# A change to a kernel

A Trainium2 kernel in raw Bass. Each change is traced through the code before it is run; then its result is given, and at the end why.

## The inputs

From the reference program:

~~~python
kernel_name = 'mk_adj_preln_d4_adj_128_38d3dd'
~~~

The reference program's inputs, by name, type and shape:

~~~text
x: float32 [64, 256, 128]
adj: float32 [256, 256]
L0_gnn_b_lin: float32 [256]
L0_gnn_a: float32 [256]
L1_gnn_Wi: float32 [128, 128]
L1_gnn_bi: float32 [128]
L1_gnn_We: float32 [256, 1]
L1_gnn_be: float32 [1]
L1_gnn_Wn: float32 [256, 128]
L1_gnn_bn: float32 [128]
L1_gnn_Wm: float32 [256, 128]
L1_gnn_bm: float32 [128]
L2_gnn_q: float32 [128, 128]
L2_gnn_k: float32 [128, 128]
L2_gnn_v: float32 [128, 128]
L3_gnn_w3_w: float32 [128, 256]
L3_gnn_w3_b: float32 [128]
L3_gnn_u3_w: float32 [128, 128]
L3_gnn_u3_b: float32 [128]
L3_gnn_w4_w: float32 [128, 256]
L3_gnn_w4_b: float32 [128]
L3_gnn_w5_w: float32 [128, 256]
L3_gnn_w5_b: float32 [128]
L3_gnn_u5_w: float32 [128, 128]
L3_gnn_u5_b: float32 [128]
~~~

## The kernel

This version passes the check below. Parts that the changes do not touch are left out, as marked.

~~~python
from contextlib import ExitStack
import concourse.bass as bass
from concourse import mybir
F32 = mybir.dt.float32
ALU = mybir.AluOpType
ACT = mybir.ActivationFunctionType
AXIS = mybir.AxisListType
P = 128
N = 256
NB = N // P
E = 256
EC = E // P
NEG_SLOPE0 = 0.2
# ... lines 14 to 17 left out
GROUPS = 4
ROWS = P // GROUPS
LOTS_B = EC * ROWS
LOTS = 2 * LOTS_B
BLOCKS = GROUPS * NB
RING = 8
ROUNDS = LOTS // RING
LEAD = 3
POST = dict(score=5, exp=6, transpose=10, copy=11, aggregate=12, tanh=14, residual=15)
PRE = dict(stats=40, norm=43, transpose=46, copy=49, project=57, evacuate=61)
# ... lines 28 to 31 left out
LN3 = dict(stats=2, norm=5, transpose=9, copy=10)
L3_AT, L3_PERIOD = 12, 22
L3 = dict(message=0, copy=2, gates=4, reset=7, update=9, candidate=10, z_gate=12, tanh=13, state=15, transpose=18, back=20)
# ... lines 35 to 45 stand in the diff
    for half in (0, LOTS_B):
        put(vector, POST, half, score=7, transpose=1.5, residual=3.4)
# ... lines 48 to 56 stand in the diff
    put(scalar, L2, 0, copy=9.6, tanh=9.6, exp=9.5)
# ... lines 58 to 74 stand in the diff
        for at in (POST["score"], POST["transpose"], PRE["stats"]):
            spare[half + at] += 1
    for at in (LN1["stats"], LN2["stats"], LN3["stats"], L1["elu"], L1["recv_elu"], L2["residual"]):
        spare[at] += 1
    for s in range(STEPS):
# ... lines 80 to 85 stand in the diff
    PAIRS = BATCHES // 2
    x_rows = x.rearrange("b (r p) d -> b p r d", p=P)
    out_rows = out.rearrange("b (r p) d -> b p r d", p=P)
# ... lines 89 to 96 left out
        def at(self, per_turn, more):
            if self.it is None:
                return per_turn * self.m + more
            return self.it * per_turn + (2 * per_turn + more)
    def need(eng, sem, value):
        if isinstance(value, int) and value <= 0:
            return
        eng.wait_ge(sem, value)
# ... lines 105 to 111 left out
    with ExitStack() as ctx:
        def sb(name, shape):
            return ctx.enter_context(nc.sbuf_tensor(name, shape, F32))
        def bank(name):
            return ctx.enter_context(nc.psum_tensor(name, [P, 512], F32))
        def sem(name):
            return ctx.enter_context(nc.semaphore(name))
        ident = sb("ident", [P, P])
# ... lines 120 to 123 left out
        A = sb("A", [P, NB, N])
        AT = sb("AT", [P, NB, N])
        a_col = sb("a_col", [P, EC])
        a_lin = sb("a_lin", [P, EC])
# ... lines 128 to 135 stand in the diff
        Wi = sb("Wi", [P, P])
        We = sb("We", [P, 2])
        be = sb("be", [P, 1])
        We_tgt_wide = sb("We_tgt_wide", [P, P])
        Wn = sb("Wn", [P, 2, P])
        Wm = sb("Wm", [P, 2, P])
        bm_half = sb("bm_half", [1, P])
        cols = sb("cols", [P, 7])
        bias3 = sb("bias3", [P, 3])
        raw2 = sb("raw2", [P, 2, P])
        Wv = sb("Wv", [P, P])
# ... lines 147 to 151 left out
        qT, kT, u3T, u5T_half = (turned[:, n, :] for n in range(4))
        X0 = sb("X0", [P, 2, NB, P])
# ... lines 154 to 160 stand in the diff
        mv0 = sb("mv0", [P, NB, 2])
        var0 = sb("var0", [P, NB])
# ... lines 163 to 187 left out
        h1T = sb("h1T", [P, 2 * N])
        exp1 = sb("exp1", [P, 2 * N])
        xhT = sb("xhT", [P, 2 * N])
        xh = sb("xh", [P, 4, P])
        src_bias = sb("src_bias", [P, 4])
        edge = sb("edge", [P, 2, NB, N])
        aggT = sb("aggT", [P, 2 * N])
        selfT = sb("selfT", [P, 2 * N])
        exp1r = sb("exp1r", [P, 2 * N])
        recvT = sb("recvT", [P, 2 * N])
        h2T = sb("h2T", [P, 2 * N])
        YT = sb("YT", [P, 2 * N])
        HV = sb("HV", [P, 4, P + 1])
# ... lines 201 to 208 left out
        rh = sb("rh", [P, 2 * N])
        cand = sb("cand", [P, 2 * N])
# ... lines 211 to 217 stand in the diff
        gp_const, dve_const, pe_const = sem("gp_const"), sem("dve_const"), sem("pe_const")
# ... lines 219 to 228 stand in the diff
        ln_stats = [sem(f"ln{n}_stats") for n in (1, 2, 3)]
        ln_mv = [sem(f"ln{n}_mv") for n in (1, 2, 3)]
        ln_eps = [sem(f"ln{n}_eps") for n in (1, 2, 3)]
        ln_rstd = [sem(f"ln{n}_rstd") for n in (1, 2, 3)]
        ln_shift = [sem(f"ln{n}_shift") for n in (1, 2, 3)]
        h_ready = [sem(f"h{n}_ready") for n in (1, 2, 3)]
        hT_psum = [sem(f"h{n}T_psum") for n in (1, 2, 3)]
        hT_ready = [sem(f"h{n}T_ready") for n in (1, 2, 3)]
        xh_psum, xh_exp, xh_min, xhT_ready = (sem(n) for n in "xh_psum xh_exp xh_min xhT_ready".split())
        edge_psum, src_ready, xh_ready, edge_tanh, edge_ready = (sem(n) for n in "edge_psum src_ready xh_ready edge_tanh edge_ready".split())
        agg1_psum, aggT_ready, selfT_ready = (sem(n) for n in "agg1_psum aggT_ready selfT_ready".split())
        recv_psum, recv_exp, recv_min, recvT_ready = (sem(n) for n in "recv_psum recv_exp recv_min recvT_ready".split())
        out1_psum, x2_ready = sem("out1_psum"), sem("x2_ready")
        y_psum, yT_ready, hv_ready, logit_psum, tanh2_ready = (sem(n) for n in "y_psum yT_ready hv_ready logit_psum tanh2_ready".split())
        exp2_ready, weight2_ready, agg2_psum, inv2_ready, x3_ready = (sem(n) for n in "exp2_ready weight2_ready agg2_psum inv2_ready x3_ready".split())
        x3_held = sem("x3_held")
        m_psum, mT_ready, r_psum, tr_ready, rh_ready, z_psum, tz_ready = (sem(n) for n in "m_psum mT_ready r_psum tr_ready rh_ready z_psum tz_ready".split())
        cand_psum, cand_ready, diff_ready, gated_ready = (sem(n) for n in "cand_psum cand_ready diff_ready gated_ready".split())
        state_ready, state_psum, state_back = (sem(n) for n in "state_ready state_psum state_back".split())
        out_ready, out_stored = sem("out_ready"), sem("out_stored")
# ... lines 249 to 258 left out
        def _(sp):
            def load(dst, src, done=loaded_rest):
                sp.dma_start(dst, src, allow_slow_non_contiguous=True).then_inc(done, 16)
            sp.sem_inc(out_stored, 16)
# ... lines 263 to 303 left out
        def _(gp):
            gp.memset(ident[:], 0.0).then_inc(gp_const, 1)
# ... lines 306 to 311 stand in the diff
                gp.tensor_tensor(minus_mean_, mean, minus_one[:, 0:width], ALU.mult)
                gp.tensor_tensor(eps_var, var_, eps[:, 0:width], ALU.add).then_inc(sem_eps, 1)
                gp.wait_ge(sem_eps, value)
                gp.tensor_tensor(rstd_, eps_var, minus_half[:, 0:width], ALU.pow).then_inc(sem_rstd, 1)
                gp.wait_ge(sem_rstd, value)
                gp.tensor_tensor(shift_, minus_mean_, rstd_, ALU.mult).then_inc(sem_shift, 1)
            def pre(value):
                norm_factors(mv0[:, :, 0], mv0[:, :, 1], var0[:], rstd0[:], minus_mean0[:], shift0[:], NB,
                             pre_mv, pre_eps, pre_rstd, pre_shift, value)
# ... lines 321 to 330 stand in the diff
                        if t == ln["stats"] and runs:
                            norm(n, turn)
            run_turns(gp, body)
        @block.vector
        def _(dve):
            def constant(ins, step, done=dve_const):
                ins.then_inc(done, 1)
                dve.wait_ge(done, step)
            def setup_layer0():
                constant(dve.memset(a_window[:], 0.0), 2)
                dve.wait_ge(loaded, 16 * LOADS0)
                dve.tensor_scalar(a_window[:, :, ROWS - 1:ROWS], a_col[:].unsqueeze(2), 1.0 - NEG_SLOPE0, None, ALU.mult)
# ... lines 343 to 353 stand in the diff
                    dve.memset(ones[:], 1.0)
                    dve.memset(HV[:, :, P:P + 1], 1.0)
                    dve.tensor_copy(We_tgt_wide[:], We[:, 1:2].to_broadcast([P, P]))
# ... lines 357 to 363 left out
                if t == SETUP_REST["vector_turned"]:
                    dve.wait_ge(pe_rest_const, 1)
                    dve.tensor_copy(turned[:, 0:3], R1[:, 0:3 * P].rearrange("p (n k) -> p n k", n=3))
                    dve.tensor_scalar(turned[:, 3], R1[:, 3 * P:4 * P], 0.5, None, ALU.mult)
                    constant(dve.tensor_copy(W345[:], R0[:, 0:3 * P].rearrange("p (n k) -> p n k", n=3)), 5, dve_rest_const)
                    constant(dve.tensor_tensor(W345[:, 0], W345[:, 0], W345[:, 1], ALU.subtract), DVE_REST_TURNED, dve_rest_const)
# ... lines 370 to 422 stand in the diff
                                                        lin_i[:, y, r:r + 1], ALU.subtract, ALU.add)
                    last.then_inc(exp_bias_ready, 1)
# ... lines 425 to 431 stand in the diff
                    dve.wait_ge(tanh0_ready, value)
                    dve.scalar_tensor_tensor(X1[:, NB * y:NB * y + NB], tanh0[:], 0.5, X0[:, y], ALU.mult,
                                             ALU.add).then_inc(x1_ready, 1)
            def stats(t, ln, n, src, pair):
                if t == ln["stats"]:
# ... lines 437 to 443 stand in the diff
                        last = dve.bn_aggr(mv[:, n, r], st[:, n, r])
                    last.then_inc(ln_mv[n], 1)
# ... lines 446 to 452 stand in the diff
                pair = turn.at(1, 0)
                if t == LN1["stats"]:
# ... lines 455 to 461 stand in the diff
                if t == L1["mask"]:
                    dve.wait_ge(edge_tanh, pair)
                    for y in range(2):
                        last = dve.scalar_tensor_tensor(edge[:, y], edge[:, y], 1.0, maskT[:], ALU.add, ALU.mult)
                    last.then_inc(edge_ready, 1)
                if t == L1["agg_copy"]:
# ... lines 468 to 474 stand in the diff
                                      ALU.add).then_inc(x2_ready, 1)
            def layer2(t, turn):
# ... lines 477 to 480 left out
                if t == L2["mask"]:
                    dve.wait_ge(exp2_ready, pair)
                    dve.tensor_tensor(weight2[:], weight2[:], AT[:].unsqueeze(1).to_broadcast([P, 2, NB, N]),
# ... lines 484 to 497 stand in the diff
            def layer3(t, turn):
                pair = turn.at(1, -1)
                if t == LN3["stats"]:
# ... lines 501 to 505 left out
                for cols_, blocks_, _, gates, step, _ in layer3_parts(turn, s):
                    if p == L3["update"]:
                        dve.wait_ge(tr_ready, step)
                        dve.scalar_tensor_tensor(rh[:, cols_], tr[:, cols_], 1.0, h3T[:, cols_], ALU.add, ALU.mult).then_inc(rh_ready, 1)
# ... lines 510 to 521 stand in the diff
                    if p == L3["back"] and s == STEPS - 1:
                        dve.wait_ge(state_psum, step)
                        dve.wait_ge(out_stored, turn.at(32, -48))
                        dve.tensor_tensor(OUT[:, blocks_], rows(gates[:, cols_]), X3_held[:, blocks_], ALU.add).then_inc(out_ready, 1)
# ... lines 526 to 550 left out
        def _(act):
            def blocks(turn, t):
                y, p = divmod(t, LOTS_B)
                row, c = divmod(p, EC)
                place, rnd = t % RING, t // RING
# ... lines 556 to 566 stand in the diff
                    act.wait_ge(pre_shift, value)
                    for r in range(NB):
                        last = act.activation(H0[:, y, r], X0[:, y, r], ACT.Relu, bias=shift0[:, r:r + 1], scale=rstd0[:, r:r + 1])
                    last.then_inc(h0_ready, 1)
                if p == PRE["copy"]:
# ... lines 572 to 582 stand in the diff
                    for r in range(NB):
                        last = act.activation(prob[:, r], S[y][:, r * N:(r + 1) * N], ACT.Exp, bias=exp_bias[:, r:r + 1],
                                              accum_out=row_sum[:, r:r + 1])
                    last.then_inc(prob_ready, 1)
                if p == POST["copy"]:
                    act.wait_ge(probT_psum, value)
                    act.activation(probT[:], PB[:].rearrange("p (r i) -> p r i", r=NB), ACT.Copy).then_inc(probT_ready, 1)
                if p == POST["tanh"]:
                    act.wait_ge(attn_psum, value)
                    act.wait_ge(half_inv_ready, value)
# ... lines 593 to 601 left out
            def layer1(t, turn):
                pair = turn.at(1, 0)
                norm(t, LN1, 0, X1, h1, pair)
                if t == LN1["copy"]:
                    act.wait_ge(hT_psum[0], pair)
# ... lines 607 to 616 stand in the diff
                        for r in range(NB):
                            n = NB * y + r
                            last = act.activation(edge[:, y, r], S[1][:, y * N:(y + 1) * N], ACT.Tanh,
                                                  bias=src_bias[:, n:n + 1], scale=0.5)
# ... lines 621 to 643 stand in the diff
                if t == L2["exp"]:
                    act.wait_ge(tanh2_ready, pair)
                    act.activation(weight2[:], logit2[:], ACT.Exp, scale=LOGIT_BOUND2).then_inc(exp2_ready, 1)
            def layer3(t, turn):
                pair = turn.at(1, -1)
                norm(t, LN3, 2, X3_held, h3, pair)
                if t == LN3["copy"]:
                    act.wait_ge(hT_psum[2], pair)
                    act.activation(h3T[:], R0[:], ACT.Copy).then_inc(hT_ready[2], 1)
# ... lines 653 to 655 left out
                for cols_, blocks_, messages, gates, step, _ in layer3_parts(turn, s):
                    if p == L3["copy"]:
                        act.wait_ge(m_psum, step)
                        act.activation(mT[:, cols_], messages[:, cols_], ACT.Copy).then_inc(mT_ready, 1)
                    if p == L3["reset"]:
                        act.wait_ge(r_psum, step)
                        act.activation(tr[:, cols_], gates[:, cols_], ACT.Tanh, bias=bias3[:, 1:2], scale=0.5).then_inc(tr_ready, 1)
                    if p == L3["z_gate"]:
                        act.wait_ge(z_psum, step)
                        act.activation(tz[:, cols_], gates[:, cols_], ACT.Tanh, bias=bias3[:, 0:1], scale=0.5).then_inc(tz_ready, 1)
                    if p == L3["tanh"]:
                        act.wait_ge(cand_psum, step)
                        act.activation(cand[:, cols_], messages[:, cols_], ACT.Tanh, bias=bias3[:, 2:3]).then_inc(cand_ready, 1)
                    if p == L3["back"] and s < STEPS - 1:
                        act.wait_ge(state_psum, step)
                        act.activation(h3[:, blocks_], rows(gates[:, cols_]), ACT.Copy).then_inc(state_back, 1)
# ... lines 672 to 692 left out
        def _(pe):
            def mm(dst, lhsT, rhs, start=True, stop=True):
                return pe.matmul(dst, lhsT, rhs, start=start, stop=stop)
            def setup_layer0():
                pe.wait_ge(gp_const, 2)
                pe.wait_ge(loaded, 16 * LOADS0)
                for j in range(NB):
                    for i in range(NB):
# ... lines 701 to 711 stand in the diff
                    pe.wait_ge(loaded_rest, 16 * LOADS_REST)
                    for n, w in enumerate((raw2[:, 0], raw2[:, 1], rawu[:, 0], rawu[:, 1])):
                        pe.transpose(R1[:, n * P:(n + 1) * P], w, ident[:])
# ... lines 715 to 718 left out
                if t == SETUP_REST["product"]:
                    pe.wait_ge(dve_rest_const, DVE_REST_TURNED)
                    mm(R0[:, 0:P], qT, kT).then_inc(pe_rest_const, 1)
                if t == SETUP_REST["ready"]:
                    pe.wait_ge(dve_rest_const, DVE_REST_ALL)
            def lot(turn, t):
                y, p = divmod(t, LOTS_B)
                row, c = divmod(p, EC)
                place, rnd = t % RING, t // RING
                if p == 0:
                    need(pe, prob_ready, turn.at(2, y - 1))
                    if y == 0:
                        need(pe, x3_ready, turn.at(1, -1))
# ... lines 732 to 744 stand in the diff
                last.then_inc(freed[place], 1)
            def pre(p, y, value, bank_read=None):
                if p == PRE["transpose"]:
                    pe.wait_ge(h0_ready, value)
# ... lines 749 to 751 left out
                if p == PRE["project"]:
                    pe.wait_ge(h0T_ready, value)
                    if bank_read is not None:
# ... lines 755 to 764 stand in the diff
                    for j in range(NB):
                        for i in range(NB):
                            last = pe.transpose(PB[:, j * N + i * P:j * N + (i + 1) * P], prob[:, i, j * P:(j + 1) * P], ident[:])
                    last.then_inc(probT_psum, 1)
                if p == POST["aggregate"]:
                    pe.wait_ge(probT_ready, value)
# ... lines 771 to 774 left out
            def turn_blocks(n, bank_):
                for r in range(4):
                    last = pe.transpose(bank_[:, r * P:(r + 1) * P], (h1, h2, h3)[n][:, r], ident[:])
                last.then_inc(hT_psum[n], 1)
            def layer1(t, turn):
                pair = turn.at(1, 0)
                if t == LN1["transpose"]:
                    pe.wait_ge(h_ready[0], pair)
# ... lines 783 to 812 stand in the diff
                        mm(S[1][:, n * P:(n + 1) * P], ones[0:1, :], bm_half[:], True, False)
                        mm(S[1][:, n * P:(n + 1) * P], recvT[:, n * P:(n + 1) * P], Wm[:, 0], False, False)
                        last = mm(S[1][:, n * P:(n + 1) * P], xhT[:, n * P:(n + 1) * P], Wm[:, 1], False, True)
                    last.then_inc(out1_psum, 1)
            def layer2(t, turn):
# ... lines 818 to 842 stand in the diff
                                          HV[:, NB * y + r], r == 0, r == NB - 1)
                    last.then_inc(agg2_psum, 1)
            def layer3(t, turn):
# ... lines 846 to 852 left out
                for cols_, blocks_, messages, gates, step, back in layer3_parts(turn, s):
                    if p == L3["message"]:
                        if s == 0:
                            pe.wait_ge(hT_ready[2], pair)
# ... lines 857 to 862 left out
                    if p == L3["gates"]:
                        pe.wait_ge(mT_ready, step)
                        mm(gates[:, cols_], W345[:, 1], mT[:, cols_], True, False)
                        mm(gates[:, cols_], u3T, h3T[:, cols_], False, True).then_inc(r_psum, 1)
                        mm(messages[:, cols_], W345[:, 2], mT[:, cols_], True, False)
                    if p == L3["candidate"]:
                        pe.wait_ge(tr_ready, step)
                        pe.matmul(gates[:, cols_], W345[:, 0], mT[:, cols_], start=False, stop=True,
                                  skip_group_check=True).then_inc(z_psum, 1)
                        pe.wait_ge(rh_ready, step)
                        mm(messages[:, cols_], u5T_half, rh[:, cols_], False, True).then_inc(cand_psum, 1)
# ... lines 874 to 881 left out
            pe.wait_ge(dve_const, DVE_CONST_ALL)
# ... lines 883 to 907 left out
def kernel(**inputs):
# ... lines 909 to 913 left out
    for name in _INS:
        a = np.ascontiguousarray(inputs[name])
        arrays[f"in_{name}"] = a
        args.append(nc.dram_tensor(f"in_{name}", a.shape, mybir.dt.from_np(a.dtype), kind="ExternalInput").ap())
# ... lines 918 to 921 left out
~~~

## The check

Each version is built for the chip and then run in the instruction-level simulator with its race detector on. The run must end, and the outputs must be finite and agree with the reference within bounds. A version can fail by a data race, a semaphore race, a deadlock, NaN or inf, wrong values, a read of memory that it has not written, or a refusal by the build. The simulator fills memory that was never written with NaN and refuses most reads of bytes that still belong to an earlier tile.

## Change 1, to the kernel above

~~~diff
--- before.py
+++ after.py
@@ -35,11 +35,12 @@
 SRC_COLS = slice(2 * N - 4, 2 * N)
 LOADS0, LOADS_REST = 3, 21
 SETUP_REST = dict(vector_raw=12, transpose=14, vector_turned=20, product=24, vector_product=30, ready=34)
-DVE_CONST_A_LIN, DVE_CONST_ALL = 4, 7
+DVE_CONST_A_LIN, DVE_CONST_ALL = 4, 9
 DVE_REST_TURNED, DVE_REST_ALL = 6, 7
-VECTOR_BLOCK, SCALAR_BLOCK = 2.63, 3.62
+VECTOR_BLOCK, VECTOR_START, SCALAR_BLOCK, POOL_BLOCK = 2.67, 0.69, 3.57, 4.5
+LARGEST = 3.4028234e38
 def stage_costs():
-    vector, scalar = [0.0] * LOTS, [0.0] * LOTS
+    vector, scalar, pool = [0.0] * LOTS, [0.0] * LOTS, [0.0] * LOTS
     def put(costs, table, at, **stages):
         for name, cost in stages.items():
             costs[at + table[name]] += cost
@@ -48,9 +49,11 @@
         put(scalar, POST, half, exp=10, copy=4.8, tanh=5)
         put(vector, PRE, half, stats=5.5, evacuate=0.6)
         put(scalar, PRE, half, norm=5, copy=2.6, evacuate=12)
+        put(pool, PRE, half, stats=20)
     for ln in (LN1, LN2, LN3):
         put(vector, ln, 0, stats=11)
         put(scalar, ln, 0, norm=10, copy=4.8)
+        put(pool, ln, 0, stats=20)
     put(vector, L1, 0, elu=10, edge_copy=1.3, mask=12, agg_copy=6, recv_elu=10, residual=6)
     put(scalar, L1, 0, exp=5.7, edge_copy=4.8, tanh=14.2, agg_copy=4.8, recv_exp=5.7)
     put(vector, L2, 0, mask=11.4, residual=11.8)
@@ -58,17 +61,21 @@
     for s in range(STEPS):
         put(vector, L3, L3_AT + s * L3_PERIOD, update=6, state=18)
         put(scalar, L3, L3_AT + s * L3_PERIOD, copy=4.8, reset=5.7, z_gate=5.7, tanh=5.7, back=4.8 if s < STEPS - 1 else 0)
-    return vector, scalar
+    return vector, scalar, pool
 def share_blocks():
-    vector, scalar = stage_costs()
-    shares, v, s = [], 0.0, 0.0
+    vector, scalar, pool = stage_costs()
+    shares, v, s, q = [], 0.0, 0.0, 0.0
     for t in range(LOTS):
-        n = min(range(1, BLOCKS), key=lambda n: max(v + (BLOCKS - n) * VECTOR_BLOCK, s + n * SCALAR_BLOCK))
-        shares.append(n)
-        v += (BLOCKS - n) * VECTOR_BLOCK + vector[t]
-        s += n * SCALAR_BLOCK + scalar[t]
+        def ends(share):
+            d, g, a = share
+            return sorted((v + VECTOR_START * (1 + d % 2) + d * VECTOR_BLOCK, q + g * POOL_BLOCK, s + a * SCALAR_BLOCK), reverse=True)
+        d, g, a = min(((d, BLOCKS - d - a, a) for d in range(1, BLOCKS) for a in range(1, BLOCKS - d)), key=ends)
+        shares.append((d, g, a))
+        v += VECTOR_START * (1 + d % 2) + d * VECTOR_BLOCK + vector[t]
+        q += g * POOL_BLOCK + pool[t]
+        s += a * SCALAR_BLOCK + scalar[t]
     return shares
-ACT_BLOCKS = share_blocks()
+SHARES = share_blocks()
 def spare_blocks():
     spare = [0] * LOTS
     for half in (0, LOTS_B):
@@ -80,6 +87,29 @@
         spare[L3_AT + s * L3_PERIOD + L3["state"]] += 2
     return spare
 SPARE_BLOCKS = spare_blocks()
+def vector_pieces(t):
+    left, held = SHARES[t][0], []
+    for _ in range(SPARE_BLOCKS[t]):
+        if left >= 2:
+            size = 2 if left >= 4 and left % 2 == 0 else 1
+            held.insert(0, (left - size, left))
+            left -= size
+    first = [(0, left - left % 2)] if left > 1 else []
+    if left % 2:
+        first.append((left - 1, left))
+    return first + held, len(first)
+PIECES = [vector_pieces(t) for t in range(LOTS)]
+def group_half(n):
+    return divmod(n, NB)
+def node(t, n):
+    row = t % LOTS_B // EC
+    g, half = group_half(n)
+    return half * P + g * ROWS + row
+def scalar_runs(y, c, n):
+    mine = [n >= BLOCKS - SHARES[y * LOTS_B + row * EC + c][2] for row in range(ROWS)]
+    edges = [row for row in range(ROWS) if mine[row] and (row == 0 or not mine[row - 1])]
+    ends = [row + 1 for row in range(ROWS) if mine[row] and (row == ROWS - 1 or not mine[row + 1])]
+    return list(zip(edges, ends))
 def gnn_stack(nc, x, adj, L0_b, L0_a, L1_Wi, L1_bi, L1_We, L1_be, L1_Wn, L1_bn, L1_Wm, L1_bm, L2_q, L2_k, L2_v,
               L3_w3_w, L3_w3_b, L3_u3_w, L3_u3_b, L3_w4_w, L3_w4_b, L3_w5_w, L3_w5_b, L3_u5_w, L3_u5_b, out):
     BATCHES = x.shape[0]
@@ -128,8 +158,12 @@
         a_lin_wide = sb("a_lin_wide", [P, EC, P])
         a_window = sb("a_window", [P, EC, 2 * ROWS - 1])
         b0_col = sb("b0_col", [P, EC])
-        w_lin = sb("w_lin", [P, 3])
-        w2_lin_wide = sb("w2_lin_wide", [P, P])
+        AT_minus = sb("AT_minus", [P, N])
+        w_lin = sb("w_lin", [P, 4])
+        w_lin4 = sb("w_lin4", [P, 4])
+        w2_lin = sb("w2_lin", [P, 1])
+        by_max = sb("by_max", [P, EC, 2, NB, P])
+        lin_w = sb("lin_w", [P, 2, NB, P])
         A_bias = sb("A_bias", [P, NB, N])
         maskT = sb("maskT", [P, NB, N])
         maskT_tmp = sb("maskT_tmp", [P, NB, N])
@@ -154,7 +188,7 @@
         H0 = sb("H0", [P, 2, NB, P])
         H0T = sb("H0T", [P, 2, N])
         U = sb("U", [P, 2, EC, N])
-        V = sb("V", [P, 2, EC, N])
+        W = sb("W", [P, 2, EC, N])
         lin_i = sb("lin_i", [P, 2, NB])
         ring = sb("ring", [P, RING, GROUPS, NB * N])
         st0 = sb("st0", [P, NB, 6])
@@ -211,7 +245,7 @@
         diff = sb("diff", [P, 2 * N])
         gated = sb("gated", [P, 2 * N])
         S = [bank("S0"), bank("S1")]
-        V_bank = [bank("V0"), bank("V1")]
+        W_bank = [bank("W0"), bank("W1")]
         PA, PB = bank("PA"), bank("PB")
         R0, R1 = bank("R0"), bank("R1")
         loaded = sem("loaded")
@@ -219,10 +253,12 @@
         loaded_rest, dve_rest_const, pe_rest_const = sem("loaded_rest"), sem("dve_rest_const"), sem("pe_rest_const")
         by_dve = [sem(f"by_dve{n}") for n in range(RING)]
         by_act = [sem(f"by_act{n}") for n in range(RING)]
+        by_pool = [sem(f"by_pool{n}") for n in range(RING)]
+        mask_ones, mask_set, pool_begun = sem("mask_ones"), sem("mask_set"), sem("pool_begun")
         freed = [sem(f"freed{n}") for n in range(RING)]
         x_loaded, pre_stats, pre_mv, pre_eps, pre_rstd = (sem(n) for n in "x_loaded pre_stats pre_mv pre_eps pre_rstd".split())
         pre_shift, h0_ready, h0T_psum, h0T_ready = (sem(n) for n in "pre_shift h0_ready h0T_psum h0T_ready".split())
-        uv_psum, u_ready, v_ready = (sem(n) for n in "uv_psum u_ready v_ready".split())
+        uw_psum, u_ready, w_ready = (sem(n) for n in "uw_psum u_ready w_ready".split())
         max_ready, exp_bias_ready, prob_ready = (sem(n) for n in "max_ready exp_bias_ready prob_ready".split())
         probT_psum, probT_ready, inv_ready, half_inv_ready = (sem(n) for n in "probT_psum probT_ready inv_ready half_inv_ready".split())
         attn_psum, tanh0_ready, x1_ready = (sem(n) for n in "attn_psum tanh0_ready x1_ready".split())
@@ -306,6 +342,15 @@
             gp.wait_ge(gp_const, 1)
             gp.affine_select(out=ident[:], in_=ident[:], compare_op=ALU.not_equal, fill=1.0, base=0,
                              pattern=[[-1, P]], channel_multiplier=1).then_inc(gp_const, 1)
+            gp.memset(by_max[:], 1.0).then_inc(mask_ones, 1)
+            gp.wait_ge(mask_ones, 1)
+            for y in range(2):
+                for c in range(EC):
+                    for n in range(BLOCKS):
+                        g, half = group_half(n)
+                        for first, end in scalar_runs(y, c, n):
+                            gp.memset(by_max[:, c, y, half, g * ROWS + first:g * ROWS + end], 0.0)
+            gp.sem_inc(mask_set, 1)
             gp.wait_ge(dve_const, 1)
             def norm_factors(mean, var_, eps_var, rstd_, minus_mean_, shift_, width, sem_in, sem_eps, sem_rstd, sem_shift, value):
                 gp.wait_ge(sem_in, value)
@@ -321,10 +366,28 @@
             def norm(n, turn):
                 norm_factors(mv[:, n, :, 0], mv[:, n, :, 1], var[:, n], rstd[:, n], minus_mean[:, n], shift[:, n], 4,
                              ln_mv[n], ln_eps[n], ln_rstd[n], ln_shift[n], turn.at(1, -(n // 2)))
+            def blocks(turn, t):
+                y, p = divmod(t, LOTS_B)
+                row, c = divmod(p, EC)
+                place, rnd = t % RING, t // RING
+                d, count, _ = SHARES[t]
+                if p == 0:
+                    gp.wait_ge(u_ready, turn.at(2, y + 1))
+                    gp.wait_ge(w_ready, turn.at(2, y + 1))
+                need(gp, freed[place], turn.at(ROUNDS, rnd))
+                gp.sem_inc(pool_begun, 1)
+                for n in range(d, d + count):
+                    g, half = group_half(n)
+                    i = node(t, n)
+                    last = gp.tensor_scalar(ring[:, place, g, half * N:(half + 1) * N], W[:, y, c], LARGEST,
+                                            U[:, y, c, i:i + 1], ALU.min, ALU.max)
+                last.then_inc(by_pool[place], 1)
             pre(1)
             def body(turn):
                 for t in range(LOTS):
                     y, p = divmod(t, LOTS_B)
+                    if turn.has_main:
+                        blocks(turn, t)
                     if p == PRE["stats"] and turn.has_main and (y == 0 or turn.pre_next):
                         pre(turn.at(2, y + 2))
                     for n, (ln, runs) in enumerate(((LN1, turn.has_l12), (LN2, turn.has_l12), (LN3, turn.has_l3))):
@@ -343,11 +406,19 @@
                 constant(dve.tensor_scalar(a_lin[:], a_col[:], NEG_SLOPE0, None, ALU.mult), 3)
                 constant(dve.tensor_copy(a_lin_wide[:], a_lin[:].unsqueeze(2).to_broadcast([P, EC, P])), DVE_CONST_A_LIN)
                 dve.wait_ge(pe_const, 1)
+                dve.tensor_scalar(AT_minus[:], R0[:, N:2 * N], -1.0, None, ALU.mult)
                 constant(dve.tensor_copy(AT[:], R0[:].rearrange("p (r i) -> p r i", r=NB)), 5)
                 dve.wait_ge(pe_const, 2)
-                constant(dve.tensor_copy(w_lin[:], R1[:, 0:3]), 6)
-                dve.tensor_copy(w2_lin_wide[:], w_lin[:, 1:2].to_broadcast([P, P]))
-                constant(dve.tensor_scalar(A_bias[:], A[:], w_lin[:, 2:3], None, ALU.add), DVE_CONST_ALL)
+                constant(dve.tensor_copy(w_lin[:], R1[:, 0:4]), 6)
+                dve.tensor_tensor(w2_lin[:], w_lin[:, 1:2], w_lin[:, 2:3], ALU.add)
+                constant(dve.tensor_scalar(w_lin4[:], w_lin[:], (1.0 - NEG_SLOPE0) / NEG_SLOPE0, None, ALU.mult), 7)
+                dve.tensor_scalar(A_bias[:], A[:], w_lin[:, 3:4], None, ALU.add)
+                dve.wait_ge(mask_set, 1)
+                wide = lin_w[:].rearrange("p y r i -> p (y r i)")
+                constant(dve.scalar_tensor_tensor(wide, by_max[:, 0].rearrange("p y r i -> p (y r i)"), w_lin4[:, 1:2],
+                                                  w2_lin[:].to_broadcast([P, 2 * NB * P]), ALU.mult, ALU.add), 8)
+                constant(dve.scalar_tensor_tensor(wide, by_max[:, 1].rearrange("p y r i -> p (y r i)"), w_lin4[:, 2:3],
+                                                  wide, ALU.mult, ALU.add), DVE_CONST_ALL)
             def setup_rest(t):
                 if t == SETUP_REST["vector_raw"]:
                     dve.wait_ge(loaded_rest, 16 * LOADS_REST)
@@ -370,53 +441,62 @@
                 if t == SETUP_REST["vector_product"]:
                     dve.wait_ge(pe_rest_const, 2)
                     constant(dve.tensor_copy(G[:], R0[:, 0:P]), DVE_REST_ALL, dve_rest_const)
-            lot = dict(blocks=0, done=0)
+            lot = dict(pieces=[], done=0)
             def start_lot(turn, t):
-                lot.update(turn=turn, t=t, blocks=BLOCKS - ACT_BLOCKS[t], done=0)
+                pieces, at_once = PIECES[t]
+                lot.update(turn=turn, t=t, pieces=pieces, done=0)
                 need(dve, freed[t % RING], turn.at(ROUNDS, t // RING))
                 if t % LOTS_B == 0:
-                    y = t // LOTS_B
-                    dve.wait_ge(u_ready, turn.at(2, y + 1))
-                    dve.wait_ge(v_ready, turn.at(2, y + 1))
-                while lot["done"] < max(1, lot["blocks"] - SPARE_BLOCKS[t]):
-                    one_block()
-            def one_block():
-                if lot["done"] == lot["blocks"]:
+                    dve.wait_ge(u_ready, turn.at(2, t // LOTS_B + 1))
+                while lot["done"] < at_once:
+                    one_piece()
+            def one_piece():
+                if lot["done"] == len(lot["pieces"]):
                     return
-                y, p = divmod(lot["t"], LOTS_B)
+                t = lot["t"]
+                y, p = divmod(t, LOTS_B)
                 row, c = divmod(p, EC)
-                place = lot["t"] % RING
-                g, half = divmod(lot["done"], NB)
-                i = half * P + g * ROWS + row
-                block_ = dve.tensor_scalar(ring[:, place, g, half * N:(half + 1) * N], V[:, y, c],
-                                           U[:, y, c, i:i + 1], 0.0, ALU.add, ALU.max)
+                place = t % RING
+                first, end = lot["pieces"][lot["done"]]
+                g, half = group_half(first)
+                w = W_bank[y][:, c * N:(c + 1) * N]
+                if end - first == 1:
+                    i = node(t, first)
+                    piece = dve.tensor_tensor(ring[:, place, g, half * N:(half + 1) * N],
+                                              U[:, y, c, i:i + 1].to_broadcast([P, N]), w, ALU.max)
+                else:
+                    groups = (end - first) // NB
+                    u = U[:, y, c].rearrange("p (h g w) -> p g h w", h=NB, g=GROUPS)[:, g:g + groups, :, row]
+                    piece = dve.tensor_tensor(ring[:, place, g:g + groups].rearrange("p g (h j) -> p g h j", h=NB),
+                                              u.unsqueeze(3).to_broadcast([P, groups, NB, N]),
+                                              w.unsqueeze(1).unsqueeze(1).to_broadcast([P, groups, NB, N]), ALU.max)
                 lot["done"] += 1
-                if lot["done"] == lot["blocks"]:
-                    block_.then_inc(by_dve[place], 1)
+                if lot["done"] == len(lot["pieces"]):
+                    piece.then_inc(by_dve[place], 1)
             def finish_lot():
-                while lot["done"] < lot["blocks"]:
-                    one_block()
+                while lot["done"] < len(lot["pieces"]):
+                    one_piece()
             def pre(p, y, value):
                 if p == PRE["stats"]:
                     dve.wait_ge(x_loaded, value * 16)
                     for r in range(NB):
                         last = dve.bn_stats(st0[:, r], X0[:, y, r])
                     last.then_inc(pre_stats, 1)
-                    one_block()
+                    one_piece()
                     dve.wait_ge(pre_stats, value)
                     dve.memset(wait_carrier[:], 0.0)
                     for r in range(NB):
                         last = dve.bn_aggr(mv0[:, r], st0[:, r])
                     last.then_inc(pre_mv, 1)
                 if p == PRE["evacuate"]:
-                    dve.wait_ge(uv_psum, value)
+                    dve.wait_ge(uw_psum, value)
                     dve.tensor_copy(lin_i[:, y], PA[:, N:N + NB])
             def post(p, y, value, lots_done):
                 if p == POST["score"]:
                     dve.wait_ge(freed[RING - 1], lots_done)
                     dve.tensor_reduce(neg_max[:], S[y][:].rearrange("p (r j) -> p r j", r=NB), AXIS.X, ALU.max,
                                       negate=True).then_inc(max_ready, 1)
-                    one_block()
+                    one_piece()
                     dve.wait_ge(max_ready, value)
                     for r in range(NB):
                         last = dve.scalar_tensor_tensor(exp_bias[:, r:r + 1], neg_max[:, r:r + 1], lin_i[:, y, r:r + 1],
@@ -425,7 +505,7 @@
                 if p == POST["transpose"]:
                     dve.wait_ge(prob_ready, value)
                     dve.reciprocal(inv_sum[:], row_sum[:]).then_inc(inv_ready, 1)
-                    one_block()
+                    one_piece()
                     dve.wait_ge(inv_ready, value)
                     dve.tensor_scalar(half_inv[:], inv_sum[:], 0.5, None, ALU.mult).then_inc(half_inv_ready, 1)
                 if p == POST["residual"]:
@@ -437,7 +517,7 @@
                     for r in range(4):
                         last = dve.bn_stats(st[:, n, r], src[:, r])
                     last.then_inc(ln_stats[n], 1)
-                    one_block()
+                    one_piece()
                     dve.wait_ge(ln_stats[n], pair)
                     dve.memset(wait_carrier[:], 0.0)
                     for r in range(4):
@@ -446,7 +526,7 @@
             def elu(bank_, bias, exp_, dst, sem_exp, sem_min, sem_out, turn):
                 dve.wait_ge(sem_exp, turn.at(1, 0))
                 dve.tensor_scalar(exp_[:], exp_[:], 1.0, 1.0, ALU.min, ALU.subtract).then_inc(sem_min, 1)
-                one_block()
+                one_piece()
                 dve.wait_ge(sem_min, turn.at(1, 0))
                 dve.scalar_tensor_tensor(dst[:], bank_[:], bias, exp_[:], ALU.add, ALU.max).then_inc(sem_out, 1)
             def layer1(t, turn):
@@ -455,7 +535,7 @@
                     dve.wait_ge(x1_ready, turn.at(2, 0))
                 stats(t, LN1, 0, X1, pair)
                 if t == L1["elu"]:
-                    elu(V_bank[1], cols[:, 0:1], exp1, xhT, xh_exp, xh_min, xhT_ready, turn)
+                    elu(W_bank[1], cols[:, 0:1], exp1, xhT, xh_exp, xh_min, xhT_ready, turn)
                 if t == L1["edge_copy"]:
                     dve.wait_ge(edge_psum, pair)
                     dve.tensor_scalar(src_bias[:], PA[:, SRC_COLS], be[:], 0.5, ALU.add, ALU.mult).then_inc(src_ready, 1)
@@ -468,7 +548,7 @@
                     dve.wait_ge(agg1_psum, pair)
                     dve.tensor_tensor(selfT[:], xhT[:], S[1][:], ALU.mult).then_inc(selfT_ready, 1)
                 if t == L1["recv_elu"]:
-                    elu(V_bank[1], cols[:, 1:2], exp1r, recvT, recv_exp, recv_min, recvT_ready, turn)
+                    elu(W_bank[1], cols[:, 1:2], exp1r, recvT, recv_exp, recv_min, recvT_ready, turn)
                 if t == L1["residual"]:
                     dve.wait_ge(out1_psum, pair)
                     dve.tensor_tensor(X2[:], S[1][:].rearrange("p (r d) -> p r d", r=4), X1[:],
@@ -484,14 +564,14 @@
                                       ALU.mult).then_inc(weight2_ready, 1)
                 if t == L2["residual"]:
                     dve.wait_ge(agg2_psum, pair)
-                    for y, bank_ in enumerate((S[0], V_bank[0])):
+                    for y, bank_ in enumerate((S[0], W_bank[0])):
                         sums = bank_[:, 0:NB * (P + 1)].rearrange("p (r d) -> p r d", r=NB)
                         last = dve.reciprocal(inv2[:, NB * y:NB * y + NB], sums[:, :, P])
                     last.then_inc(inv2_ready, 1)
-                    one_block()
+                    one_piece()
                     dve.wait_ge(inv2_ready, pair)
                     for n in range(4):
-                        bank_, r = (S[0], V_bank[0])[n // NB], n % NB
+                        bank_, r = (S[0], W_bank[0])[n // NB], n % NB
                         last = dve.scalar_tensor_tensor(X3[:, n], bank_[:, r * (P + 1):r * (P + 1) + P], inv2[:, n:n + 1],
                                                         X2[:, n], ALU.mult, ALU.add)
                     last.then_inc(x3_ready, 1)
@@ -510,12 +590,12 @@
                     if p == L3["state"]:
                         dve.wait_ge(cand_ready, step)
                         dve.tensor_tensor(diff[:, cols_], cand[:, cols_], h3T[:, cols_], ALU.subtract).then_inc(diff_ready, 1)
-                        one_block()
+                        one_piece()
                         dve.wait_ge(diff_ready, step)
                         dve.wait_ge(tz_ready, step)
                         dve.scalar_tensor_tensor(gated[:, cols_], tz[:, cols_], 1.0, diff[:, cols_], ALU.add,
                                                  ALU.mult).then_inc(gated_ready, 1)
-                        one_block()
+                        one_piece()
                         dve.wait_ge(gated_ready, step)
                         dve.scalar_tensor_tensor(h3T[:, cols_], gated[:, cols_], 0.5, h3T[:, cols_], ALU.mult,
                                                  ALU.add).then_inc(state_ready, 1)
@@ -556,11 +636,11 @@
                 need(act, freed[place], turn.at(ROUNDS, rnd))
                 if p == 0:
                     act.wait_ge(u_ready, turn.at(2, y + 1))
-                for n in range(BLOCKS - ACT_BLOCKS[t], BLOCKS):
-                    g, half = divmod(n, NB)
-                    i = half * P + g * ROWS + row
-                    last = act.activation(ring[:, place, g, half * N:(half + 1) * N], V_bank[y][:, c * N:(c + 1) * N], ACT.Relu,
-                                          bias=U[:, y, c, i:i + 1])
+                for n in range(BLOCKS - SHARES[t][2], BLOCKS):
+                    g, half = group_half(n)
+                    i = node(t, n)
+                    last = act.activation(ring[:, place, g, half * N:(half + 1) * N], W_bank[y][:, c * N:(c + 1) * N], ACT.Relu,
+                                          bias=U[:, y, c, i:i + 1], scale=-1.0)
                 last.then_inc(by_act[place], 1)
             def pre(p, y, value):
                 if p == PRE["norm"]:
@@ -572,11 +652,11 @@
                     act.wait_ge(h0T_psum, value)
                     act.activation(H0T[:, y], PA[:, 0:N], ACT.Copy).then_inc(h0T_ready, 1)
                 if p == PRE["evacuate"]:
-                    act.wait_ge(uv_psum, value)
+                    act.wait_ge(uw_psum, value)
                     for c in range(EC):
                         last = act.activation(U[:, y, c], PB[:, c * N:(c + 1) * N], ACT.Identity, bias=b0_col[:, c:c + 1])
                     last.then_inc(u_ready, 1)
-                    act.activation(V[:, y], V_bank[y][:].rearrange("p (c n) -> p c n", c=EC), ACT.Copy).then_inc(v_ready, 1)
+                    act.activation(W[:, y], W_bank[y][:].rearrange("p (c n) -> p c n", c=EC), ACT.Copy).then_inc(w_ready, 1)
             def post(p, y, value):
                 if p == POST["exp"]:
                     act.wait_ge(exp_bias_ready, value)
@@ -607,10 +687,10 @@
                     act.activation(h1T[:], S[1][:], ACT.Copy).then_inc(hT_ready[0], 1)
                 if t == L1["exp"]:
                     act.wait_ge(xh_psum, pair)
-                    act.activation(exp1[:], V_bank[1][:], ACT.Exp, bias=cols[:, 0:1]).then_inc(xh_exp, 1)
+                    act.activation(exp1[:], W_bank[1][:], ACT.Exp, bias=cols[:, 0:1]).then_inc(xh_exp, 1)
                 if t == L1["edge_copy"]:
                     act.wait_ge(edge_psum, pair)
-                    act.activation(xh[:], V_bank[1][:].rearrange("p (r d) -> p r d", r=4), ACT.Copy).then_inc(xh_ready, 1)
+                    act.activation(xh[:], W_bank[1][:].rearrange("p (r d) -> p r d", r=4), ACT.Copy).then_inc(xh_ready, 1)
                 if t == L1["tanh"]:
                     act.wait_ge(src_ready, pair)
                     for y in range(2):
@@ -621,23 +701,23 @@
                     last.then_inc(edge_tanh, 1)
                 if t == L1["agg_copy"]:
                     act.wait_ge(agg1_psum, pair)
-                    act.activation(aggT[:], V_bank[1][:], ACT.Copy).then_inc(aggT_ready, 1)
+                    act.activation(aggT[:], W_bank[1][:], ACT.Copy).then_inc(aggT_ready, 1)
                 if t == L1["recv_exp"]:
                     act.wait_ge(recv_psum, pair)
-                    act.activation(exp1r[:], V_bank[1][:], ACT.Exp, bias=cols[:, 1:2]).then_inc(recv_exp, 1)
+                    act.activation(exp1r[:], W_bank[1][:], ACT.Exp, bias=cols[:, 1:2]).then_inc(recv_exp, 1)
             def layer2(t, turn):
                 pair = turn.at(1, 0)
                 norm(t, LN2, 1, X2, h2, pair)
                 if t == LN2["copy"]:
                     act.wait_ge(hT_psum[1], pair)
-                    act.activation(h2T[:], V_bank[0][:], ACT.Copy).then_inc(hT_ready[1], 1)
+                    act.activation(h2T[:], W_bank[0][:], ACT.Copy).then_inc(hT_ready[1], 1)
                 if t == L2["copy"]:
                     act.wait_ge(y_psum, pair)
                     act.activation(YT[:], S[0][:], ACT.Copy).then_inc(yT_ready, 1)
-                    act.activation(HV[:, :, 0:P], V_bank[0][:].rearrange("p (r d) -> p r d", r=4), ACT.Copy).then_inc(hv_ready, 1)
+                    act.activation(HV[:, :, 0:P], W_bank[0][:].rearrange("p (r d) -> p r d", r=4), ACT.Copy).then_inc(hv_ready, 1)
                 if t == L2["tanh"]:
                     act.wait_ge(logit_psum, pair)
-                    for y, bank_ in enumerate((S[0], V_bank[0])):
+                    for y, bank_ in enumerate((S[0], W_bank[0])):
                         last = act.activation(logit2[:, y], bank_[:].rearrange("p (r n) -> p r n", r=NB), ACT.Tanh,
                                               scale=float(P) ** -0.5 / LOGIT_BOUND2)
                     last.then_inc(tanh2_ready, 1)
@@ -701,11 +781,12 @@
                         last = pe.transpose(R0[:, j * N + i * P:j * N + (i + 1) * P], A[:, i, j * P:(j + 1) * P], ident[:])
                 last.then_inc(pe_const, 1)
                 pe.wait_ge(dve_const, DVE_CONST_A_LIN)
-                for j in range(2):
-                    for c in range(EC):
-                        mm(R1[:, j:j + 1], A[:, c, j * P:(j + 1) * P], a_lin[:, c:c + 1], c == 0, c == EC - 1)
                 for c in range(EC):
-                    last = mm(R1[:, 2:3], a_lin_wide[:, c], b0_col[:, c:c + 1], c == 0, c == EC - 1)
+                    mm(R1[:, 0:1], A[:, c, 0:P], a_lin[:, c:c + 1], c == 0, c == EC - 1)
+                for c in range(EC):
+                    mm(R1[:, 1 + c:2 + c], A[:, c, P:2 * P], a_lin[:, c:c + 1])
+                for c in range(EC):
+                    last = mm(R1[:, 3:4], a_lin_wide[:, c], b0_col[:, c:c + 1], c == 0, c == EC - 1)
                 last.then_inc(pe_const, 1)
             def setup_rest(t):
                 if t == SETUP_REST["transpose"]:
@@ -732,13 +813,14 @@
                     elif turn.has_l12:
                         pe.wait_ge(x2_ready, turn.at(1, 0))
                     pe.wait_ge(h0T_ready, turn.at(2, y + 1))
-                    pe.matmul(S[y][:].rearrange("p (r j) -> p r j", r=NB), w2_lin_wide[:],
-                              H0T[:, y].unsqueeze(1).to_broadcast([P, NB, N]), start=True, stop=False,
-                              skip_group_check=True)
+                    for r in range(NB):
+                        pe.matmul(S[y][:, r * N:(r + 1) * N], lin_w[:, y, r], H0T[:, y], start=r == 0, stop=False,
+                                  skip_group_check=True)
                     pe.matmul(S[y][:].rearrange("p (r j) -> p r j", r=NB), ident[:], A_bias[:], start=False, stop=False,
                               skip_group_check=True)
                 pe.wait_ge(by_dve[place], turn.at(ROUNDS, rnd + 1))
                 pe.wait_ge(by_act[place], turn.at(ROUNDS, rnd + 1))
+                pe.wait_ge(by_pool[place], turn.at(ROUNDS, rnd + 1))
                 for g in range(GROUPS):
                     last = pe.matmul(S[y][g * ROWS:(g + 1) * ROWS, :], a_window[:, c, ROWS - 1 - row:2 * ROWS - 1 - row],
                                      ring[:, place, g], start=False, stop=p == LOTS_B - 1, skip_group_check=True)
@@ -755,10 +837,10 @@
                         pe.wait_ge(*bank_read)
                     for r in range(NB):
                         mm(PA[:, N + r:N + r + 1], H0T[:, y, r * P:(r + 1) * P], w_lin[:, 0:1])
-                    for j, bank_ in enumerate((PB, V_bank[y])):
+                    for j, bank_ in enumerate((PB, W_bank[y])):
                         for c in range(EC):
-                            last = mm(bank_[:, c * N:(c + 1) * N], AT[:, j, c * P:(c + 1) * P], H0T[:, y])
-                    last.then_inc(uv_psum, 1)
+                            last = mm(bank_[:, c * N:(c + 1) * N], (AT[:, 0], AT_minus)[j][:, c * P:(c + 1) * P], H0T[:, y])
+                    last.then_inc(uw_psum, 1)
             def post(p, y, value):
                 if p == POST["transpose"]:
                     pe.wait_ge(prob_ready, value)
@@ -783,30 +865,30 @@
                     turn_blocks(0, S[1])
                 if t == L1["project"]:
                     pe.wait_ge(hT_ready[0], pair)
-                    mm(V_bank[1][:], Wi[:], h1T[:]).then_inc(xh_psum, 1)
+                    mm(W_bank[1][:], Wi[:], h1T[:]).then_inc(xh_psum, 1)
                 if t == L1["edge_terms"]:
                     pe.wait_ge(xhT_ready, pair)
                     mm(S[1][:], We_tgt_wide[:], xhT[:])
                     for n in range(4):
                         mm(PA[:, SRC_COLS.start + n:SRC_COLS.start + n + 1], xhT[:, n * P:(n + 1) * P], We[:, 0:1])
                     for n in range(4):
-                        last = pe.transpose(V_bank[1][:, n * P:(n + 1) * P], xhT[:, n * P:(n + 1) * P], ident[:])
+                        last = pe.transpose(W_bank[1][:, n * P:(n + 1) * P], xhT[:, n * P:(n + 1) * P], ident[:])
                     last.then_inc(edge_psum, 1)
                 if t == L1["aggregate"]:
                     pe.wait_ge(xh_ready, pair)
                     pe.wait_ge(edge_ready, pair)
                     for y in range(2):
                         for r in range(NB):
-                            mm(V_bank[1][:, y * N:(y + 1) * N], xh[:, NB * y + r], edge[:, y, r], r == 0, r == NB - 1)
+                            mm(W_bank[1][:, y * N:(y + 1) * N], xh[:, NB * y + r], edge[:, y, r], r == 0, r == NB - 1)
                     for y in range(2):
                         for r in range(NB):
                             last = mm(S[1][:, y * N:(y + 1) * N], ones[:], edge[:, y, r], r == 0, r == NB - 1)
                     last.then_inc(agg1_psum, 1)
                 if t == L1["receive"]:
                     pe.wait_ge(aggT_ready, pair)
-                    mm(V_bank[1][:], Wn[:, 0], aggT[:], True, False)
+                    mm(W_bank[1][:], Wn[:, 0], aggT[:], True, False)
                     pe.wait_ge(selfT_ready, pair)
-                    mm(V_bank[1][:], Wn[:, 1], selfT[:], False, True).then_inc(recv_psum, 1)
+                    mm(W_bank[1][:], Wn[:, 1], selfT[:], False, True).then_inc(recv_psum, 1)
                 if t == L1["out"]:
                     pe.wait_ge(recvT_ready, pair)
                     for n in range(4):
@@ -818,25 +900,25 @@
                 pair = turn.at(1, 0)
                 if t == LN2["transpose"]:
                     pe.wait_ge(h_ready[1], pair)
-                    turn_blocks(1, V_bank[0])
+                    turn_blocks(1, W_bank[0])
                 if t == L2["project"]:
                     pe.wait_ge(hT_ready[1], pair)
                     pe.wait_ge(prob_ready, turn.at(2, 1 if turn.has_main else 0))
                     mm(S[0][:], G[:], h2T[:])
                     for n in range(4):
-                        last = mm(V_bank[0][:, n * P:(n + 1) * P], h2T[:, n * P:(n + 1) * P], Wv[:])
+                        last = mm(W_bank[0][:, n * P:(n + 1) * P], h2T[:, n * P:(n + 1) * P], Wv[:])
                     last.then_inc(y_psum, 1)
                 if t == L2["scores"]:
                     pe.wait_ge(yT_ready, pair)
                     pe.wait_ge(hv_ready, pair)
-                    for y, bank_ in enumerate((S[0], V_bank[0])):
+                    for y, bank_ in enumerate((S[0], W_bank[0])):
                         for r in range(NB):
                             n = NB * y + r
                             last = mm(bank_[:, r * N:(r + 1) * N], h2T[:, n * P:(n + 1) * P], YT[:, y * N:(y + 1) * N])
                     last.then_inc(logit_psum, 1)
                 if t == L2["aggregate"]:
                     pe.wait_ge(weight2_ready, pair)
-                    for y, bank_ in enumerate((S[0], V_bank[0])):
+                    for y, bank_ in enumerate((S[0], W_bank[0])):
                         for i in range(NB):
                             for r in range(NB):
                                 last = mm(bank_[:, i * (P + 1):(i + 1) * (P + 1)], weight2[:, y, r, i * P:(i + 1) * P],
~~~

### Trace

1. The diff, in order.
- Constants: `DVE_CONST_ALL` 7→9, a Pool cost column, `SHARES` of (vector, pool, scalar) blocks, `vector_pieces`, `node`, `scalar_runs`.
- SBUF: `AT_minus`, `w_lin` of 4 columns, `w_lin4`, `w2_lin`, `by_max`, `lin_w`; `V`→`W`. PSUM: `V_bank`→`W_bank`.
- Semaphores: `by_pool` ×8, `mask_ones`, `mask_set`, `pool_begun`; `uv_psum`, `v_ready` renamed.
- Pool: mask memsets, `blocks`.
- Vector: setup, pieces that read `W_bank`.
- Scalar: `scale=-1.0`.
- PE: `R1` columns, `lin_w` seed, `by_pool` wait, `AT_minus` projection.

2. Algebra. W = -V, so max(U, W) = relu(U+V) - V, while ScalarE gives relu(-W+U) = relu(U+V). Rows of a max block lack the V term. The seed must add 0.8·a·V there. `w_lin` column 1+c is A[:, c, P:2P]ᵀ times `a_lin` (0.2a), and `w_lin4` multiplies by 0.8/0.2 = 4, giving 0.8a. `lin_w` = `w2_lin` + mask0·`w_lin4[1]` + mask1·`w_lin4[2]`, and `w2_lin` sums columns 1 and 2, the old w2. The signs agree.

3. Mask indices. BLOCKS = 4·2 = 8, ROWS = 32. Block n gives g = n//2, half = n%2; output row g·32+row in half. `by_max[:, c, y, half, g*ROWS+first:...]` is zeroed for n ≥ 8-a. ScalarE's loop is `range(BLOCKS - SHARES[t][2], BLOCKS)` with t = y·64 + row·2 + c, which is the index used by `scalar_runs`. They match.

4. Pieces. d = 5 with two spares: left 5 gives size 1, held (4,5); left 4 gives size 2, held (2,4); first is (0,2). d = 3 with two spares: (2,3), then (1,2), first (0,1). d = 1: first (0,1). No piece of two starts odd. For a pair, u is `(h g w)` with 2·4·32 = 256, at [.., row], i = half·128+g·32+row, equal to `node`. Output is [P, groups, 2, 256]. Pool takes d to d+count-1, ScalarE the rest, each at least one, so all `last` values exist.

5. PSUM flags. `R1[:, 0:1]` accumulates over two matmuls and finishes; columns 1, 2 then start and stop singly; column 3 accumulates. A later start clears bits, not data, and no open group is hurt. In S[y], r=0 starts and covers columns 0–255; r=1 without start finds clear bits in 256–511 and overwrites. `A_bias` then adds everywhere. Closed.

6. Setup order. `AT_minus` and `AT` read R0 after `pe_const` 1. `w_lin` waits step 6; `w2_lin` precedes the increment to 7, which is waited; `lin_w` steps 8 and 9 are each waited. PE waits `DVE_CONST_ALL` = 9 before the loop. Gp's mask work precedes `gp.wait_ge(dve_const, 1)`, and the vector waits `mask_set` only after step 7, so there is no cycle.

7. Is `gp.sem_inc(mask_set, 1)` a completion signal for the zeroing memsets? The memset of ones is waited through `mask_ones`, but the zeroing memsets carry no increment. The Trainium skill's PSUM page says an increment on a sequencer-only instruction can fire before dispatched engine work completes. On the chip this is weak. The vector's read of `by_max` comes after DMA loads, transposes, two PE rounds and several vector steps; still, no printed semaphore orders the last memset's completion. Whether the detector treats this standalone increment as ordered behind its engine's earlier work is not decided by the printed lines. It stays open as a possible B.

8. Buffer lifetimes. The vector now reads `W_bank[y]` directly with only `u_ready`. ScalarE increments `u_ready` after waiting `uw_psum`, whose increment sits on the last `W_bank` matmul, so the data is there. Overwrite: PE waits both `by_dve` and `by_act` for each lot, so its later write to the bank comes after the vector's last piece just as after ScalarE's. `W` in SBUF is read by Pool; PE waits `by_pool` before the lots end, and the next evacuation of `W` follows `uw_psum` from PE. Ring slots: Pool waits `freed` at `turn.at(ROUNDS, rnd)`, as the other two do.

9. Do the vector and ScalarE read one bank together? Yes: `w = W_bank[y][:, c * N:(c + 1) * N]` and `ACT.Relu` from the same slice, unordered. The PSUM page says that on silicon such read pairs raise a collision, quadrant by quadrant. Both are reads, so no value depends on order in a memory model; the page's effect belongs to hardware cycles. Whether the check's simulator counts concurrent reads as a bank conflict is not printed. This is the riskiest access.

10. Operand rules. `tensor_tensor` has one PSUM input and one SBUF input, within the limit of one PSUM tensor input. Three free dimensions appear also in the `weight2` multiplication. Pool's `tensor_scalar` reads only SBUF (`W`, `U`), min with 3.4028234e38 then max with the pointer; finite values pass through unchanged. `scale=-1.0` is an immediate.

11. Deadlock. Pool runs `blocks` of lot t before the norm of trip t. At t = 0 it needs `u_ready` 1, supplied through `pre(1)` issued earlier. At a middle trip it needs `freed` from lot t-8, and PE's lead is 3, so PE has only to reach that lot; the norms it needs there were issued by Pool at earlier trips. The last trips follow alike. `pool_begun` has no waiter and cannot hang anything.

12. Space: `by_max` 4096 B, `lin_w` 2048, `AT_minus` 1024, less 512 for the dropped tensor; small growth. Eleven new semaphores join a printed list below the 256 on the core, of which some are reserved.

13. Weighing. Arithmetic, indices, lifetimes and waits agree. Two doubts of kind B remain, the shared bank reads (step 9) and the standalone increment (step 7); neither changes computed values in an ordered simulation. The new bank read is closed against overwrite by `pe.wait_ge(by_dve[place], turn.at(ROUNDS, rnd + 1))`. The forecast is a pass, with a race as the main alternative.

Verdict before the run: it passes the check (chance of passing: 60 in 100).

### Result

The version failed with a data race.

~~~text
RaceCondition: Single-core race (core 0)
READ(by_max) without proper synchronization with prior op WRITE(by_max) which is Pool instruction #9, but this READ is only synchronized with Pool instructions through #8.
Prior Instruction I-160 :  PL Memset wait:S[mask_ones]>=1 out=[dt.float32@by_max_set+169:[[1024, 128], [1, 1]]] mode=Const constant=0 
Current Instruction I-2708 : DVE TensorScalarPtr wait:S[mask_set]>=1 out=[dt.float32@lin_w_set:[[512, 128], [1, 512]]] in=[dt.float32@by_max_set:[[1024, 128], [1, 512]], dt.float32@w_lin4_set+1:[[4, 128], [1, 1]], dt.float32@w2_lin_set:[[1, 128], [0, 512]]] op0=AluOpType.mult reverse0=False op1=AluOpType.add reverse1=False apply_transpose=False is_tensor_scalar_addr=False is_scalar_tensor_tensor=True is_tensor_tensor_scan=False negate_second_output=False  update:S[dve_const]++1
~~~

## Trying a fix

Step 7 found this. I-160, Pool instruction #9, is a zeroing memset of `by_max`; I-2708 reads `by_max` after `mask_set`, which covers Pool only through #8. The increment must fire on the last zeroing memset's completion. The similar `pool_begun` increment has no printed waiter.

~~~diff
--- before.py
+++ after.py
@@ -350,6 +350,6 @@
                         g, half = group_half(n)
                         for first, end in scalar_runs(y, c, n):
-                            gp.memset(by_max[:, c, y, half, g * ROWS + first:g * ROWS + end], 0.0)
-            gp.sem_inc(mask_set, 1)
+                            last = gp.memset(by_max[:, c, y, half, g * ROWS + first:g * ROWS + end], 0.0)
+            last.then_inc(mask_set, 1)
             gp.wait_ge(dve_const, 1)
             def norm_factors(mean, var_, eps_var, rstd_, minus_mean_, shift_, width, sem_in, sem_eps, sem_rstd, sem_shift, value):
~~~

The increment now belongs to the last zeroing memset, so the vector's wait covers the earlier Pool memsets too, as other `last.then_inc` lines here rely on. Every share gives ScalarE at least one block, so block 7 always leaves a final memset. Counts and space are unchanged, and no wait is added. The first race may have hidden a later fault in the shared bank reads or the Pool blocks; a pass is likelier. Chance of passing: 80 in 100.

The patched version failed with a data race.

~~~text
PsumBankConflict: PSUM bank conflict (core 0): DVE READ(W0) and the earlier Activation READ(W0) both use PSUM bank 2, partitions 0-31, and nothing orders them: the earlier instruction is Activation instruction #6 and engine DVE is only synchronized with Activation instructions through #5. Two engines may not access one 2048-byte PSUM bank within the same 32-partition quadrant at the same time, reads included and whether or not their bytes overlap (here partitions 0-127 on Activation and 0-127 on DVE): the bank is one single-ported RAM per partition and the hardware does not arbitrate. On trn2 the NEFF runs to completion and NRT reports TRAINIUM_NC_ERROR_TYPE_PSUM_COLLISION (NRT_EXEC_COMPLETED_WITH_ERR, code 1004), a colliding read can return corrupted data and a colliding Activation or DVE write is mostly dropped; measured for every pairing of a PE write, an Activation read or write and a DVE read or write in one block, clean across quadrants and across banks. Order the two with a semaphore wait, or put them on different banks. (neuron-cc's scheduler fences such pairs, in a pass conc
~~~

### A second try, on top of the first

The first cause was right: the `by_max` race is gone, and this bank conflict, which it hid, now shows; step 9 named the vector's read of this bank, there beside ScalarE's block reads, as its riskiest access. The text is cut in its closing note. DVE reads `W_bank[0]` in `one_piece`. Activation instruction #6 is, by count, the copy to `W`: two norm activations, one `H0T` copy, two `U` activations, then that copy. `u_ready` sits on #5, so `start_lot` may read while #6 reads; ScalarE's block reads of the same bank follow, unordered too. The change set this off by reading PSUM where `V` in SBUF was read, and by dropping the vector's `v_ready` wait. The vector must leave the bank to ScalarE: it takes `W`, as Pool does, after `w_ready`. That wait alone with the PSUM read would leave the block reads unordered.

~~~diff
--- before.py
+++ after.py
@@ -449,4 +449,5 @@
                 if t % LOTS_B == 0:
                     dve.wait_ge(u_ready, turn.at(2, t // LOTS_B + 1))
+                    dve.wait_ge(w_ready, turn.at(2, t // LOTS_B + 1))
                 while lot["done"] < at_once:
                     one_piece()
@@ -460,5 +461,5 @@
                 first, end = lot["pieces"][lot["done"]]
                 g, half = group_half(first)
-                w = W_bank[y][:, c * N:(c + 1) * N]
+                w = W[:, y, c]
                 if end - first == 1:
                     i = node(t, first)
~~~

Both piece shapes then read `W` from SBUF, with the same [P, N] values, and no vector piece touches `W_bank`. The restored wait mirrors the old `v_ready` wait, so it adds no cycle, and PE's `by_dve` wait still precedes the next evacuation into `W`. No semaphore or space is added. Both inputs start at partition 0. A hidden fault in later turns, Pool's blocks or the numeric bounds remains possible, but a pass is clearly likelier. Chance of passing: 84 in 100.

The patched version passed the check.

The runs confirm both cures, and that the checker counts reads alone as a bank conflict; the version was not run on a chip. The count that makes Activation instruction #6 the copy to `W` assumes that the left-out setup lines of ScalarE put no other instruction before the norm activations. "The vector must leave the bank to ScalarE" is too strong: ScalarE could take `W` and the vector keep the bank, both after `w_ready`. Given up are the vector pieces' direct reads of `W_bank`. The kept `u_ready` wait orders nothing that `w_ready` does not, and the bare `gp.sem_inc(pool_begun, 1)` has no printed waiter.

## Why change 1 failed

The PSUM page of the Trainium skill gives the first rule: the sequencer waits for earlier instructions to be dispatched, not completed, so here the separate `gp.sem_inc`, with no wait or drain after the zeroing memsets, reports none of them finished. An increment on the last memset serves, because each Q7 core works in order, these memsets span the same partitions from start 0, and an instruction completes only when all eight cores are done.

On a chip the order is equally missing. Whether stale ones would be read depends on timing, since vector setup leaves slack; not run.

The second rule is on the same page: two engines may not access one bank in one quadrant at the same time, reads included; colliding reads mostly return wrong data.

Before the change there was no mask to hand over, and the vector read `V` in SBUF after `v_ready`, while ScalarE alone read the bank for the blocks.

The trace in hindsight. Step 7 found the place and the right page, but left the point open, on whether the detector credits a standalone increment; the loads and PE rounds it lists are timing, which orders nothing. Step 13 discounted it because it would not change values "in an ordered simulation", although the check fails on the missing order itself. The memsets without `then_inc` and the bare `gp.sem_inc(mask_set, 1)` were enough to forecast a race.

Step 9 is also too mild: it says that no value depends on order "in a memory model", and leaves out that on the PSUM page colliding reads return wrong data as well as raising an error. The second run answered its open question: the checker refuses such reads. Step 8 missed the evacuation half: `u_ready` is raised before ScalarE copies `W_bank[y]` into `W`. In the patched version the vector pieces wait for `w_ready` and read `W[:, y, c]`, so neither pair is left.

To carry over. When a change hands one engine's writes to another through a semaphore, check that the increment sits on the last writing instruction, on a later compute instruction of that engine, or on a drain after it; a standalone `sem_inc` after it, with no wait for those writes or drain between, signals dispatch, not completion. When it moves a read to PSUM, look for another engine on the same bank and quadrant that nothing orders against it, even one that only reads.
